# A change to a kernel

A Trainium2 kernel in raw Bass for eight cores. Each change is traced through the code before it is run; then its result is given, and at the end why.

## The inputs

From the reference program:

~~~python
kernel_name = 'mk_seq_postln_d1_jaxref_r8_8a362b'
~~~

The reference program's inputs, by name, type and shape, before any split over the cores:

~~~text
L0_attn_x: float32 [16, 512, 128]
L0_attn_Wq: float32 [128, 128]
L0_attn_bq: float32 [128]
L0_attn_Wk: float32 [128, 128]
L0_attn_bk: float32 [128]
L0_attn_Wv: float32 [128, 128]
L0_attn_bv: float32 [128]
L0_attn_Wo: float32 [128, 128]
L0_attn_bo: float32 [128]
L0_attn_Wks: float32 [128]
L0_attn_bks: float32 []
L0_ffn_gate_w: float32 [8, 128]
L0_ffn_w1: float32 [8, 128, 128]
L0_ffn_w2: float32 [8, 128, 128]
L0_ffn_w3: float32 [8, 128, 128]
L0_ffn_w1s: float32 [1, 128, 128]
L0_ffn_w2s: float32 [1, 128, 128]
L0_ffn_w3s: float32 [1, 128, 128]
~~~

## The kernel

This version passes the check below. Parts that the changes do not touch are left out, as marked.

~~~python
from contextlib import ExitStack
import numpy as np
import concourse.bass as bass
from concourse import mybir
ALU = mybir.AluOpType
ACT = mybir.ActivationFunctionType
F32 = mybir.dt.float32
BF16 = mybir.dt.bfloat16
F32R = mybir.dt.float32r
AX_X = mybir.AxisListType.X
CORES = 8
P = 128
BATCH, T, C = 16, 512, 128
SEQS = BATCH // CORES
HEADS = 16
HS = C // HEADS
KEEP = 64
QB = 64
NBLK = T // QB
NCAND = NBLK - 1
TURNS = SEQS * NBLK
EXPERTS = 8
NE = EXPERTS + 1
HIDDEN = 128
TILES = T // P
UNITS = 2
UT = SEQS * TILES // UNITS
UTOK = UT * P
SCALE = 1.0 / HS ** 0.5
EPS = 1e-5
MASKED = -1e30
KVS = 2 * C + 1
HALVES = 2
SLOTS = HEADS // HALVES
PAIRS = SLOTS // 2
GRP = 4
VW = C + HS
VRING = 3
KRING = 3
SHARED = EXPERTS
ORDER = [SHARED] + list(range(EXPERTS))
N_UP = UNITS * NE
BIG = -MASKED
CONST_PARTS = [("ident", P), ("before", P), ("seen", P), ("future", P), ("future0", P), ("minus_same", P),
               ("slot", KEEP), ("times", QB), ("lower8", EXPERTS * EXPERTS), ("head", SLOTS)]
def shape_constants():
    r = np.arange(P)[:, None]
    c = np.arange(P)[None, :]
    u = r % QB
# ... lines 50 to 62 left out
def post_ln_layer(nc, x, x_t, wq_t, bq, w_kvs, b_kvs, wo_t, bo, gate_t, w1, w3, w2, consts, out):
    gate_dram = nc.dram_tensor("gate_dram", (UNITS, EXPERTS, UTOK), F32, kind="Internal").ap()
    with ExitStack() as ctx:
        def sb(name, shape, dt=F32):
            return ctx.enter_context(nc.sbuf_tensor(name, shape, dt))
        def bank(name):
            return ctx.enter_context(nc.psum_tensor(name, [P, 512], F32))
        def sem(name):
            return ctx.enter_context(nc.semaphore(name))
        table = sb("table", [P, sum(w for _, w in CONST_PARTS)])
        at, tables = 0, {}
# ... lines 74 to 81 left out
        minus_same_bf = sb("minus_same_bf", [P, P], BF16)
# ... lines 83 to 105 left out
        qbd_hl = sb("qbd_hl", [P, SEQS, NBLK, 2, SLOTS, QB], F32R)
        qbd_bf = sb("qbd_bf", [P, SEQS, NBLK, SLOTS, QB], BF16)
        kvs = sb("kvs", [P, SEQS, 2, KVS])
        vals = sb("vals", [P, SEQS, VRING, GRP * VW])
        kt_hi = sb("kt_hi", [P, SEQS, KRING, P], F32R)
        kt_lo = sb("kt_lo", [P, SEQS, KRING, P], F32R)
        kt_bf = sb("kt_bf", [P, SEQS, KRING, P], BF16)
# ... lines 113 to 120 left out
        probs = sb("probs", [P, 2, HEADS, QB])
# ... lines 122 to 133 left out
        x1t = xt_sb
        lmax = sb("lmax", [P, UT])
        lsub = sb("lsub", [P, UT, EXPERTS])
        lexp = sb("lexp", [P, UT, EXPERTS])
        lsum = sb("lsum", [P, UT])
        linv = sb("linv", [P, UT])
        score = sb("score", [P, UT, EXPERTS])
        better = sb("better", [P, UT, EXPERTS, EXPERTS])
        equal = sb("equal", [P, UT, EXPERTS, EXPERTS])
        rank8 = sb("rank8", [P, UT, EXPERTS])
        gate = sb("gate", [P, UT, EXPERTS])
        gate_rows = sb("gate_rows", [EXPERTS, UTOK])
        gate_b = [sb("gate_b", [P, EXPERTS, UTOK]),
                  qbd_bf[:].rearrange("p s k j q -> p (s k j q)").bitcast(F32).rearrange("p (e t) -> p e t", e=EXPERTS)]
        n_in = 2 * NE * HIDDEN
        arrivals = gate_b[0][:].rearrange("p e t -> p (e t)")
        w_in = arrivals[:, 0:n_in].rearrange("p (w e h) -> p w e h", w=2, e=NE)
        xe = kvs[:].rearrange("p s k v -> p (s k v)")[:, 0:2 * UTOK].rearrange("p (b t) -> p b t", b=2)
        halves_of_x = q_hl[:].rearrange("p s k v q -> p s (k v q)").rearrange("p s (w t) -> p s w t", w=2)
        x_hi, x_lo = halves_of_x[:, :, 0, :], halves_of_x[:, :, 1, :]
        silu_g = probs[:, 0].rearrange("p h q -> p (h q)").rearrange("p (b t) -> p b t", t=UTOK)
        hid = probs[:, 1].rearrange("p h q -> p (h q)").rearrange("p (b t) -> p b t", t=UTOK)
        z2 = z1
        y_sb = xn_sb[:].rearrange("p s t c -> p (s t) c").rearrange("p (u j) c -> p u j c", j=UT)
        bank_a = [bank("bank_a0"), bank("bank_a1")]
        bank_b = [bank("bank_b0"), bank("bank_b1")]
        bank_kv = [bank("bank_kv0"), bank("bank_kv1")]
        bank_o = bank("bank_o")
        bank_m = bank("bank_m")
        wq_in, wkvs_in, bias_in, bo_in = sem("wq_in"), sem("wkvs_in"), sem("bias_in"), sem("bo_in")
        spread_bf_in, spread_hl_in = [sem("spread_bf_in0"), sem("spread_bf_in1")], [sem("spread_hl_in0"), sem("spread_hl_in1")]
        table_in, weights_in = sem("table_in"), sem("weights_in")
        xt_in = [sem(f"xt_in{s}") for s in range(SEQS)]
        xn_in = sem("xn_in")
        gate_out = sem("gate_out")
        gate_in = [[sem(f"gate_in{u}_{e}") for e in range(EXPERTS)] for u in range(UNITS)]
        y_out = sem("y_out")
        q_done, kv_done, tp_done, count_done = sem("q_done"), sem("kv_done"), sem("tp_done"), sem("count_done")
        a_done, b_done, o_done, y_done = sem("a_done"), sem("b_done"), sem("o_done"), sem("y_done")
        x1t_done, logit_done, gatet_done = sem("x1t_done"), sem("logit_done"), sem("gatet_done")
        g_done, u_done, ffn_done = sem("g_done"), sem("u_done"), sem("ffn_done")
        q_ready, kt_ready, exp_done = sem("q_ready"), sem("kt_ready"), sem("exp_done")
        qlo_ready, maxmask_ready = sem("qlo_ready"), sem("maxmask_ready")
        bq_row_ready, bq_done, bq_ready = sem("bq_row_ready"), sem("bq_done"), sem("bq_ready")
        bq_in, qbd_zeroed, wq_ready, wkvs_ready = sem("bq_in"), sem("qbd_zeroed"), sem("wq_ready"), sem("wkvs_ready")
        bias_ready, bias_new_zeroed, bias_new_ready = sem("bias_ready"), sem("bias_new_zeroed"), sem("bias_new_ready")
        x1t_ready, lexp_ready, gate_rows_ready = sem("x1t_ready"), sem("lexp_ready"), sem("gate_rows_ready")
        silu_done, x_hi_ready, w_hi_ready = sem("silu_done"), sem("x_hi_ready"), sem("w_hi_ready")
        wo_in = sem("wo_in")
        tables_ready, ones_zeroed = sem("tables_ready"), sem("ones_zeroed")
        qbf_ready, qhi_ready, q_lo_done = sem("qbf_ready"), sem("qhi_ready"), sem("q_lo_done")
        kvs_ready, ties_done, beats_ready = sem("kvs_ready"), sem("ties_done"), sem("beats_ready")
        perm_ready, mask_ready, max_ready = sem("perm_ready"), sem("mask_ready"), sem("max_ready")
        rden_done, attn_ready, z1_ready = sem("rden_done"), sem("attn_ready"), sem("z1_ready")
        stats_done, mv_ready, x1_ready, shift_ready = sem("stats_done"), sem("mv_ready"), sem("x1_ready"), sem("shift_ready")
        gate_step, lsub_ready, gate_ready = sem("gate_step"), sem("lsub_ready"), sem("gate_ready")
        hid_ready, x_lo_ready = sem("hid_ready"), [sem("x_lo_ready0"), sem("x_lo_ready1")]
        z2_ready, stats2_done, mv2_ready, y_ready = sem("z2_ready"), sem("stats2_done"), sem("mv2_ready"), sem("y_ready")
        half_set, vals_zeroed = sem("half_set"), sem("vals_zeroed")
        kt_lo_ready, kt_hi_ready, vals_ready = sem("kt_lo_ready"), sem("kt_hi_ready"), sem("vals_ready")
        weighted, res_ready, w_lo_ready = sem("weighted"), sem("res_ready"), sem("w_lo_ready")
        var_done, rstd_ready = sem("var_done"), sem("rstd_ready")
        var2_done, rstd2_ready, xe_ready = sem("var2_done"), sem("rstd2_ready"), sem("xe_ready")
        N_WEIGHTS = 4
        HALF_ROWS = [slice(P // HALVES * g, P // HALVES * (g + 1)) for g in range(HALVES)]
        FIRST = 2
        SPREAD = 16 * SLOTS
        ZEROING = 3
        W_PIECE = NE // 3
        W_PIECES = [(w, slice(e, e + W_PIECE)) for w in range(2) for e in range(0, NE, W_PIECE)]
        W_HI_AT, W_LO_AT = 7, 8
        BY_POOL = (6,)
        def wait(eng, s, count):
            if count > 0:
                eng.wait_ge(s, count)
        def turn_of(i):
            return i % SEQS, i // SEQS
        def cand_of(k):
            return max(k, 1)
        def nth(s, c):
            return SEQS * (c - 1) + s + 1
        def by_head_dim(ap):
            return ap.rearrange("p (g s d) -> p g d s", g=HALVES, s=SLOTS)
        def in_rows(ap):
            return ap.rearrange("p (g d s) -> p g d s", g=HALVES, s=SLOTS)
        def slot_rows(h):
            return slice(h, P, SLOTS)
        def nth_tile(s, t):
            return SEQS * t + s + 1
        def place(s, t):
            half = TILES // UNITS
            return t // half, half * s + t % half
        def y_bank(s, t):
            return bank_o if (s, t) == (SEQS - 1, TILES - 1) else bank_m
        def mask_of(s, k):
            return mask0[:] if k == 0 else mask[:, s, k - 1, :]
        def banks_of(n):
            return bank_a if n % 2 == 0 else bank_b
        def x_of(n):
            return x1t[:, n // NE, :] if n % NE == 0 else xe[:, n % 2, :]
        block = ctx.enter_context(nc.Block())
        @block.sync
        def _(sp):
            sp.dma_start(xt_sb[:, 0, :], x_t[0]).then_inc(xt_in[0], 16)
            sp.dma_start(wkvs_in_sb[:], w_kvs).then_inc(wkvs_in, 16)
            sp.dma_start(table[:], consts).then_inc(table_in, 16)
            sp.dma_start(xt_sb[:, 1, :], x_t[1]).then_inc(xt_in[1], 16)
            for s in range(SEQS):
                sp.dma_start(xn_sb[:, s], x[s].rearrange("(t p) c -> p t c", p=P)).then_inc(xn_in, 16)
            sp.wait_ge(qbd_zeroed, ZEROING)
            for s in range(SEQS):
                sp.wait_ge(q_ready, s + 1)
                for h in range(SLOTS):
                    sp.dma_start(qbd_bf[slot_rows(h), s, FIRST:NBLK, h, :],
                                 q_bf[slot_rows(h), s, FIRST * QB:T].rearrange("p (k q) -> p k q", q=QB)
                                 ).then_inc(spread_bf_in[s], 16)
                sp.wait_ge(q_lo_done, s + 1)
                for h in range(SLOTS):
                    sp.dma_start(qbd_hl[slot_rows(h), s, FIRST:NBLK, :, h, :].rearrange("p k v q -> p (k v) q").bitcast(F32),
                                 q_hl[slot_rows(h), s, FIRST:NBLK].rearrange("p k v q -> p (k v) q").bitcast(F32)
                                 ).then_inc(spread_hl_in[s], 16)
            sp.dma_start(wo_sb[:], wo_t).then_inc(wo_in, 16)
            for dst, src in [(gate_w[:], gate_t), (w_in[:, 0], w1), (w_in[:, 1], w3), (w2_sb[:], w2)]:
                sp.dma_start(dst, src).then_inc(weights_in, 16)
            for u in range(UNITS):
                sp.wait_ge(gate_rows_ready, u + 1)
                sp.dma_start(gate_dram[u], gate_rows[:]).then_inc(gate_out, 16)
                sp.wait_ge(gate_out, 16 * u + 16)
                if u == 0:
                    sp.wait_ge(w_lo_ready, len(W_PIECES))
                else:
                    sp.wait_ge(a_done, HALVES * TURNS)
                for e in range(EXPERTS):
                    sp.dma_start(gate_b[u][:, e, :], gate_dram[u, e].partition_broadcast(P)).then_inc(gate_in[u][e], 16)
            half = TILES // UNITS
            for u in range(UNITS):
                sp.wait_ge(y_ready, u + 1)
                for s in range(SEQS):
                    sp.dma_start(out[s].rearrange("(t p) c -> p t c", p=P)[:, half * u:half * (u + 1), :],
                                 y_sb[:, u, half * s:half * (s + 1), :]).then_inc(y_out, 16)
            sp.wait_ge(y_out, 16 * UNITS * SEQS)
        @block.gpsimd
        def _(pool):
            pool.memset(minus_half[:], -0.5).then_inc(half_set, 1)
            pool.memset(eps[:], EPS).then_inc(half_set, 1)
            pool.memset(too_many[:], -(KEEP - 0.5) * BIG).then_inc(half_set, 1)
            pool.memset(vals[:], 0.0).then_inc(vals_zeroed, 1)
            pool.memset(qbd_hl[:, 0, FIRST:NBLK].bitcast(F32), 0.0).then_inc(qbd_zeroed, 1)
            pool.memset(qbd_hl[:, 1, FIRST:NBLK - 3].bitcast(F32), 0.0).then_inc(qbd_zeroed, 1)
            pool.wait_ge(half_set, 3)
            pool.wait_ge(vals_zeroed, 1)
            def spread_lo(s):
                shape = [P, FIRST, SLOTS, QB]
                pool.tensor_tensor(
                    qbd_hl[:, s, 0:FIRST, 1], q_hl[:, s, 0:FIRST, 1].unsqueeze(2).to_broadcast(shape),
                    tables["head"].unsqueeze(1).unsqueeze(3).to_broadcast(shape), ALU.mult).then_inc(qlo_ready, 1)
            def chosen(s, c):
                pool.wait_ge(beats_ready, nth(s, c))
                wait(pool, kv_done, nth(s, c) - 1 if c > 1 else s)
                pool.tensor_scalar(perm[:], tables["slot"], wins[:], None, ALU.is_equal).then_inc(perm_ready, 1)
            def max_less_mask(i):
                s, k = turn_of(i)
                if k > 0:
                    pool.wait_ge(mask_ready, nth(s, k))
                for g in range(HALVES):
                    pool.wait_ge(max_ready, HALVES * i + g + 1)
                    wait(pool, b_done, HALVES * (i - 2) + g + 1 if i > 1 else 0)
                    pool.tensor_tensor(maxmask[:, i % 2, g], rowmax[:, i % 2, g].unsqueeze(2).to_broadcast([P, PAIRS, P]),
                                       mask_of(s, k).unsqueeze(1).to_broadcast([P, PAIRS, P]), ALU.add).then_inc(maxmask_ready, 1)
            def spread_values(s, c):
                pool.wait_ge(kvs_ready, nth(s, c))
                wait(pool, o_done, SEQS * (c - VRING) + s + 1 if c > VRING else 0)
                pool.tensor_copy(
                    vals[:, s, c % VRING].rearrange("p (j w) -> p j w", w=VW)[:, :, 0:C].rearrange(
                        "p j (g m) -> p j g m", g=GRP)[:, :, :, 0:HS],
                    kvs[:, s, c % 2, C:2 * C].rearrange("p (g j i) -> p j g i", g=GRP, j=GRP)).then_inc(vals_ready, 1)
            def weigh(i):
                pool.wait_ge(exp_done, HALVES * i + 2)
                e = probs[0:QB, i % 2]
                pool.tensor_tensor(e, e, tables["times"][0:QB, :].unsqueeze(1).to_broadcast([QB, HEADS, QB]),
                                   ALU.mult).then_inc(weighted, 1)
            def inverse_deviation(u, sets, moments_ready, per_unit, added, ready):
                pool.wait_ge(moments_ready, per_unit * (u + 1))
                if sets == 0:
                    wait(pool, x1_ready, u)
                pool.tensor_tensor(var[:, sets], mv[:, sets, :, 1], eps[:], ALU.add).then_inc(added, 1)
                pool.wait_ge(added, u + 1)
                pool.tensor_tensor(rstd[:, sets], var[:, sets], minus_half[:], ALU.pow).then_inc(ready, 1)
            def scale_x(n):
                u, e = n // NE, n % NE
                if e == 0:
                    return
                pool.wait_ge(gate_in[u][ORDER[e]], 16)
                if n == 1:
                    pool.wait_ge(beats_ready, nth(SEQS - 1, NCAND))
                    pool.wait_ge(tp_done, nth(SEQS - 1, NCAND))
                wait(pool, x_lo_ready[n % 2], n // 2)
                pool.tensor_tensor(x_of(n), x1t[:, u, :], gate_b[u][:, ORDER[e], :], ALU.mult).then_inc(xe_ready, 1)
            def lower_x(n):
                pool.wait_ge(x_hi_ready, n + 1)
                pool.tensor_tensor(x_lo[:, n % 2, :], x_of(n), x_hi[:, n % 2, :], ALU.subtract).then_inc(x_lo_ready[n % 2], 1)
            pool.wait_ge(table_in, 16)
            def begin(s):
                pool.wait_ge(q_lo_done, s + 1)
                spread_lo(s)
                spread_values(s, 1)
            begin(0)
            for i in range(TURNS + 2):
# ... lines 342 to 373 left out
        def _(pe):
            def mm(out_, lhs, rhs, start=True, stop=True):
                return pe.matmul(out_, lhs, rhs, start=start, stop=stop, skip_group_check=True)
            m_read = [q_lo_done, 0]
            def use_bank_m(reader, count_after):
                wait(pe, *m_read)
                m_read[:] = reader, count_after
            def turn_bq():
                pe.wait_ge(bq_row_ready, 2)
                mm(bank_o[:, 0:1], bq_row[:], ones_row[:]).then_inc(bq_done, 1)
            def queries(s):
                pe.wait_ge(xt_in[s], 16)
                use_bank_m(q_lo_done, s + 1)
                mm(bank_m[:], wq_sb[:], xt_sb[:, s, :]).then_inc(q_done, 1)
            def project(s, c):
                if c == 1:
                    pe.wait_ge(xt_in[s], 16)
                    mm(bank_kv[s][:, 0:KVS], xt_sb[:, s, 0:P], wkvs_sb[:]).then_inc(kv_done, 1)
                    return
                pe.wait_ge(mask_ready, nth(s, c - 1))
                mm(bank_kv[s][KEEP:P, 0:KVS], xt_sb[:, s, QB * c:QB * (c + 1)], wkvs_sb[:])
                pe.wait_ge(perm_ready, nth(s, c - 1))
                mm(bank_kv[s][0:KEEP, 0:KVS], perm[:], kvs[:, s, (c - 1) % 2, :]).then_inc(kv_done, 1)
            def turn(s, c):
                pe.wait_ge(kvs_ready, nth(s, c))
                pe.transpose(bank_kv[s][:, 3 * P:4 * P], kvs[:, s, c % 2, 2 * C:KVS].to_broadcast([P, P]), ident)
                use_bank_m(kt_lo_ready, nth(s, c))
                pe.transpose(bank_m[:, 0:P], kvs[:, s, c % 2, 0:C], ident).then_inc(tp_done, 1)
            def count(s, c):
                pe.wait_ge(beats_ready, nth(s, c))
                mm(bank_kv[s][:, 3 * P:4 * P], seen_bf[:], beats[:], stop=False)
                mm(bank_kv[s][:, 3 * P:4 * P], ident_bf[:], future_bf[:], start=False).then_inc(count_done, 1)
            def logits_a(i):
                s, k = turn_of(i)
                c = cand_of(k)
                if k < FIRST:
                    pe.wait_ge(qbf_ready, s + 1)
                else:
                    pe.wait_ge(spread_bf_in[s], SPREAD)
                pe.wait_ge(kt_ready, nth(s, c))
                if k > 0:
                    pe.wait_ge(mask_ready, nth(s, k))
                for g in range(HALVES):
                    wait(pe, max_ready, HALVES * (i - 1) + g + 1 if i else 0)
                    rows = HALF_ROWS[g]
                    mm(bank_a[g][:], minus_same_bf[rows, :], mask_of(s, k)[rows, :].unsqueeze(1).to_broadcast([P // HALVES, PAIRS, P]),
                       stop=False)
                for p in range(PAIRS):
                    for g in range(HALVES):
                        rows = HALF_ROWS[g]
                        last = mm(bank_a[g][:, p * P:(p + 1) * P],
                                  qbd_bf[rows, s, k, 2 * p:2 * p + 2, :].rearrange("p h q -> p (h q)"),
                                  kt_bf[rows, s, c % KRING, :], start=False, stop=p == PAIRS - 1)
                        if p == PAIRS - 1:
                            last.then_inc(a_done, 1)
            def logits_b(i):
                s, k = turn_of(i)
                c = cand_of(k)
                if k < FIRST:
                    pe.wait_ge(qhi_ready, s + 1)
                    pe.wait_ge(qlo_ready, s + 1)
                else:
                    pe.wait_ge(spread_hl_in[s], SPREAD)
                pe.wait_ge(kt_lo_ready, nth(s, c))
                for n, (k_, v) in enumerate(((kt_hi, 0), (kt_hi, 1), (kt_lo, 0))):
                    for g in range(HALVES):
                        if n == 0:
                            wait(pe, exp_done, HALVES * (i - 1) + g + 1 if i else 0)
                        rows = HALF_ROWS[g]
                        mm(bank_b[g][:], k_[rows, s, c % KRING, :], qbd_hl[rows, s, k, v].rearrange("p h q -> p (h q)"),
                           start=n == 0, stop=False)
                for g in range(HALVES):
                    pe.wait_ge(maxmask_ready, HALVES * i + g + 1)
                    for p in range(PAIRS):
                        last = mm(bank_b[g][:, p * P:(p + 1) * P],
                                  maxmask[:, i % 2, g, p], negid_bf[:],
                                  start=False, stop=p == PAIRS - 1)
                    last.then_inc(b_done, 1)
            def values(i):
                s, k = turn_of(i)
                c = cand_of(k)
                wait(pe, attn_ready, i)
                pe.wait_ge(vals_ready, nth(s, c))
                pe.wait_ge(exp_done, HALVES * i + 2)
                if k == 0:
                    pe.wait_ge(weighted, s + 1)
                for col in range(2):
                    for j in range(GRP):
                        for g in range(GRP):
                            rows = slice(32 * g, 32 * g + 32)
                            lhs = ones_head[:, j, :] if col else vals[:, s, c % VRING, C * j + 32 * g:C * j + 32 * g + 32]
                            last = mm(bank_o[rows, QB * col:QB * (col + 1)], lhs, probs[:, i % 2, GRP * g + j, :],
                                      start=col == 0 and j == 0, stop=j == GRP - 1)
                last.then_inc(o_done, 1)
            def project_out(s, t):
                n = nth_tile(s, t)
                pe.wait_ge(attn_ready, SEQS * (2 * t + 1) + s + 1)
                if n == 1:
                    pe.wait_ge(wo_in, 16)
                if n < SEQS * TILES:
                    use_bank_m(z1_ready, n)
                mm(y_bank(s, t)[:, 0:C], attn[:, s].rearrange("p k q -> p (k q)"), wo_sb[:]).then_inc(y_done, 1)
            def turn_x1(u):
                pe.wait_ge(x1_ready, u + 1)
                use_bank_m(x1t_ready, u + 1)
                for t in range(UT):
                    last = pe.transpose(bank_m[:, t * P:(t + 1) * P], x1[:, u, t, :], ident)
                last.then_inc(x1t_done, 1)
            def gate_logits(u):
                use_bank_m(lsub_ready, u + 1)
                for t in range(UT):
                    last = mm(bank_m[:, EXPERTS * t:EXPERTS * (t + 1)], x1t[:, u, t * P:(t + 1) * P], gate_w[:])
                last.then_inc(logit_done, 1)
            def turn_gates(u):
                pe.wait_ge(gate_ready, u + 1)
                use_bank_m(gate_rows_ready, u + 1)
                for t in range(UT):
                    last = pe.transpose(bank_m[0:EXPERTS, t * P:(t + 1) * P], gate[:, t, :], ident)
                last.then_inc(gatet_done, 1)
            def up(n):
                e = ORDER[n % NE]
                if n == 0:
                    pe.wait_ge(max_ready, HALVES * TURNS)
                    pe.wait_ge(w_lo_ready, len(W_PIECES))
                elif n == 1:
                    pe.wait_ge(exp_done, HALVES * TURNS)
                else:
                    pe.wait_ge(hid_ready, n - 1)
                pe.wait_ge(x_lo_ready[n % 2], n // 2 + 1)
                hi, lo = x_hi[:, n % 2, :], x_lo[:, n % 2, :]
                for w, (bank_, done) in enumerate(zip(banks_of(n), (g_done, u_done))):
                    mm(bank_[:], w_hi[:, w, e, :], hi, stop=False)
                    mm(bank_[:], w_hi[:, w, e, :], lo, start=False, stop=False)
                    mm(bank_[:], w_lo[:, w, e, :], hi, start=False).then_inc(done, 1)
            def down(n):
                u, e = n // NE, n % NE
                pe.wait_ge(hid_ready, n + 1)
                if e == 0:
                    pe.wait_ge(mask_ready, nth(SEQS - 1, NCAND))
                    pe.wait_ge(kt_lo_ready, nth(SEQS - 1, NCAND))
                for t in range(UT):
                    last = mm(bank_kv[u][:, t * C:(t + 1) * C], hid[:, n % 2, t * P:(t + 1) * P], w2_sb[:, ORDER[e], :],
                              start=e == 0 and t == 0, stop=e == NE - 1)
                if e == NE - 1:
                    last.then_inc(ffn_done, 1)
            turn_bq()
            pe.wait_ge(wq_ready, 1)
            queries(0)
            pe.wait_ge(wkvs_ready, 2)
            for s in range(SEQS):
                project(s, 1)
            pe.wait_ge(table_in, 16)
            turn(0, 1)
            pe.wait_ge(tables_ready, 1)
            for i in range(TURNS + 2):
                s, k = turn_of(i)
                s1, k1 = turn_of(i - 1)
                if 1 <= i and k1 + 2 <= NCAND:
                    turn(s1, k1 + 2)
                if i < TURNS:
                    logits_a(i)
                if i == 0:
                    queries(1)
                if i < TURNS and k < NCAND:
                    count(s, k + 1)
                if i == 13:
                    gate_logits(0)
                if 1 <= i <= TURNS:
                    logits_b(i - 1)
                if i >= 4 and turn_of(i - 4)[1] % 2 == 1:
                    project_out(turn_of(i - 4)[0], turn_of(i - 4)[1] // 2)
                if i == 14:
                    turn_gates(0)
                if i == 0:
                    turn(1, 1)
                if i < TURNS and k + 2 <= NCAND:
                    project(s, k + 2)
                if i == TURNS:
                    up(0)
                if i >= 2:
                    values(i - 2)
# ... lines 555 to 570 left out
        def _(act):
            act.dma_start(bq_in_row[:], bq.rearrange("c o -> o c")).then_inc(bq_in, 16)
            act.dma_start(wq_in_sb[:], wq_t).then_inc(wq_in, 16)
            act.dma_start(bias_k_in[:], b_kvs[:, 0:C].to_broadcast([P, C])).then_inc(bias_in, 16)
            act.dma_start(bias_all[:, C:KVS], b_kvs[:, C:KVS].to_broadcast([P, KVS - C])).then_inc(bias_in, 16)
            act.dma_start(bo_sb[:], bo.to_broadcast([P, C])).then_inc(bo_in, 16)
            act.wait_ge(half_set, 3)
            act.activation(warm[:], eps[:], ACT.Exp)
# ... lines 579 to 584 left out
            def queries(s):
                act.wait_ge(q_done, s + 1)
                act.activation(q_bf[:, s], bank_m[:], ACT.Identity, bias=bq_sb[:])
                act.activation(q_hl[:, s, :, 0, :], bank_m[:].rearrange("p (k q) -> p k q", q=QB), ACT.Identity,
                               bias=bq_sb[:]).then_inc(q_ready, 1)
            def keys(s, c):
                act.wait_ge(tp_done, nth(s, c))
                if c > KRING:
                    act.wait_ge(b_done, HALVES * (SEQS * (c - KRING) + s + 1))
                act.activation(kt_hi[:, s, c % KRING, :], bank_m[:, 0:P], ACT.Copy).then_inc(kt_hi_ready, 1)
                act.activation(kt_bf[:, s, c % KRING, :], bank_m[:, 0:P], ACT.Copy).then_inc(kt_ready, 1)
            def masks(s, c):
                act.wait_ge(count_done, nth(s, c))
                act.activation(mask[:, s, c - 1, :], bank_kv[s][:, 3 * P:4 * P], ACT.Relu, bias=too_many[:],
                               scale=BIG).then_inc(mask_ready, 1)
            def exps(i, g):
                act.wait_ge(b_done, HALVES * i + g + 1)
                act.activation(probs[:, i % 2, SLOTS * g:SLOTS * (g + 1)].rearrange("p h q -> p (h q)"),
                               bank_b[g][:], ACT.Exp, scale=SCALE).then_inc(exp_done, 1)
            def norm1(u):
                act.wait_ge(shift_ready, u + 1)
                act.wait_ge(rstd_ready, u + 1)
                for t in range(UT):
                    last = act.activation(x1[:, u, t, :], z1[:, u, t, :], ACT.Identity, bias=shift[:, t:t + 1],
                                          scale=rstd[:, 0, t:t + 1])
                last.then_inc(x1_ready, 1)
            def copy_x1t(u):
                act.wait_ge(x1t_done, u + 1)
                act.wait_ge(kv_done, nth(SEQS - 1, NCAND))
                act.activation(x1t[:, u], bank_m[:], ACT.Copy).then_inc(x1t_ready, 1)
            def exp_gates(u):
                act.wait_ge(lsub_ready, u + 1)
                act.activation(lexp[:], lsub[:], ACT.Exp).then_inc(lexp_ready, 1)
            def copy_gates(u):
                act.wait_ge(gatet_done, u + 1)
                wait(act, gate_out, 16 * u)
                act.activation(gate_rows[:], bank_m[0:EXPERTS, :], ACT.Copy).then_inc(gate_rows_ready, 1)
            def upper_x(n):
                if n < 2:
                    act.wait_ge(qhi_ready, SEQS)
                    act.wait_ge(qlo_ready, SEQS)
                    act.wait_ge(spread_hl_in[n], SPREAD)
                    act.wait_ge(b_done, HALVES * SEQS * FIRST)
                wait(act, u_done, n - 1)
                if n % NE:
                    act.wait_ge(xe_ready, n - n // NE)
                else:
                    act.wait_ge(x1t_ready, n // NE + 1)
                act.activation(x_hi[:, n % 2, :], x_of(n), ACT.Copy).then_inc(x_hi_ready, 1)
            def silu(n):
                act.wait_ge(g_done, n + 1)
                if n < 2:
                    act.wait_ge(o_done, TURNS - 1)
                wait(act, hid_ready, n - 1)
                act.activation(silu_g[:, n % 2], banks_of(n)[0][:], ACT.Silu).then_inc(silu_done, 1)
            queries(0)
# ... lines 641 to 680 left out
        def _(dve):
# ... lines 682 to 686 left out
            dve.tensor_copy(in_rows(bq_row[:]), by_head_dim(bq_in_row[:])).then_inc(bq_row_ready, 1)
            dve.memset(qbd_hl[:, 1, NBLK - 3:NBLK].bitcast(F32), 0.0).then_inc(qbd_zeroed, 1)
            dve.wait_ge(bq_done, 1)
            dve.tensor_copy(bq_sb[:], bank_o[:, 0:1]).then_inc(bq_ready, 1)
# ... lines 691 to 698 left out
            dve.tensor_copy(minus_same_bf[:], tables["minus_same"])
            dve.tensor_scalar(mask0[:], tables["future0"], BIG, None, ALU.mult).then_inc(tables_ready, 1)
            def spread(from_, to, done):
                shape = [P, FIRST, SLOTS, QB]
                dve.tensor_tensor(to, from_.unsqueeze(2).to_broadcast(shape),
                                  tables["head"].unsqueeze(1).unsqueeze(3).to_broadcast(shape), ALU.mult).then_inc(done, 1)
            def spread_bf(s):
                spread(q_bf[:, s, 0:FIRST * QB].rearrange("p (k q) -> p k q", q=QB), qbd_bf[:, s, 0:FIRST], qbf_ready)
            def spread_hi(s):
                spread(q_hl[:, s, 0:FIRST, 0], qbd_hl[:, s, 0:FIRST, 0], qhi_ready)
            def split_q(s):
                dve.wait_ge(q_ready, s + 1)
                dve.scalar_tensor_tensor(q_hl[:, s, :, 1, :], bank_m[:].rearrange("p (k q) -> p k q", q=QB), bq_sb[:],
                                         q_hl[:, s, :, 0, :], ALU.add, ALU.subtract).then_inc(q_lo_done, 1)
            def split_keys(s, c):
                dve.wait_ge(kt_hi_ready, nth(s, c))
                dve.wait_ge(kt_ready, nth(s, c))
                dve.tensor_tensor(kt_lo[:, s, c % KRING, :], bank_m[:, 0:P], kt_hi[:, s, c % KRING, :],
                                  ALU.subtract).then_inc(kt_lo_ready, 1)
            def candidates(s, c):
                dve.wait_ge(kv_done, nth(s, c))
                if c > 2:
                    dve.wait_ge(vals_ready, nth(s, c - 2))
                bias = bias_all if c == 1 else bias_new
                if c == 2 and s == 0:
                    dve.wait_ge(bias_new_ready, 1)
                dve.tensor_tensor(kvs[:, s, c % 2, :], bank_kv[s][:, 0:KVS], bias[:], ALU.add).then_inc(kvs_ready, 1)
            def ranks(s, c):
                dve.wait_ge(tp_done, nth(s, c))
                own = kvs[:, s, c % 2, 2 * C:KVS]
                others = bank_kv[s][:, 3 * P:4 * P]
                dve.scalar_tensor_tensor(ties[:], others, own, tables["before"], ALU.is_equal, ALU.mult).then_inc(ties_done, 1)
                dve.wait_ge(ties_done, nth(s, c))
                wait(dve, count_done, nth(s, c) - 1)
                wait(dve, perm_ready, min(nth(s, c) - 1, SEQS * (NCAND - 1)))
                dve.scalar_tensor_tensor(beats[:], others, own, ties[:], ALU.is_lt, ALU.add,
                                         accum_out=wins[:]).then_inc(beats_ready, 1)
            def maxima(i):
                wait(dve, maxmask_ready, HALVES * (i - 1))
                for g in range(HALVES):
                    dve.wait_ge(a_done, HALVES * i + g + 1)
                    dve.tensor_reduce(rowmax[:, i % 2, g], bank_a[g][:].rearrange("p (a j) -> p a j", a=PAIRS),
                                      AX_X, ALU.max).then_inc(max_ready, 1)
            def normalise(i):
                s, k = turn_of(i)
                dve.wait_ge(o_done, i + 1)
                dve.reciprocal(rden[:], bank_o[:, QB:2 * QB]).then_inc(rden_done, 1)
                dve.wait_ge(rden_done, i + 1)
                if k >= 2 and k % 2 == 0:
                    dve.wait_ge(y_done, nth_tile(s, k // 2 - 1))
                dve.tensor_tensor(attn[:, s, k % 2, :], bank_o[:, 0:QB], rden[:], ALU.mult).then_inc(attn_ready, 1)
            def residual(s, t):
                u, j = place(s, t)
                n = nth_tile(s, t)
                dve.wait_ge(y_done, n)
                if t == 0:
                    dve.wait_ge(res_ready, s + 1)
                dve.tensor_tensor(z1[:, u, j, :], y_bank(s, t)[:, 0:C], xn_sb[:, s, t, :], ALU.add).then_inc(z1_ready, 1)
            def tile_moments(s, t):
                u, j = place(s, t)
                n = nth_tile(s, t)
                dve.wait_ge(z1_ready, n)
                if s == 0 and t == TILES // UNITS:
                    dve.wait_ge(shift_ready, 1)
                dve.bn_stats(stats[:, 0, j, :], z1[:, u, j, :]).then_inc(stats_done, 1)
                dve.wait_ge(stats_done, n)
                dve.bn_aggr(mv[:, 0, j, :], stats[:, 0, j, :]).then_inc(mv_ready, 1)
            def shift1(u):
                dve.wait_ge(rstd_ready, u + 1)
                wait(dve, x1_ready, u)
                dve.scalar_tensor_tensor(shift[:], mv[:, 0, :, 0], -1.0, rstd[:, 0], ALU.mult, ALU.mult).then_inc(shift_ready, 1)
            def norm2_moments(u):
                dve.wait_ge(ffn_done, u + 1)
                dve.tensor_tensor(z2[:, u], bank_kv[u][:].rearrange("p (t c) -> p t c", c=C), x1[:, u], ALU.add).then_inc(z2_ready, 1)
                dve.wait_ge(z2_ready, u + 1)
                for t in range(UT):
                    dve.bn_stats(stats[:, 1, t, :], z2[:, u, t, :]).then_inc(stats2_done, 1)
                dve.wait_ge(stats2_done, UT * (u + 1))
                for t in range(UT):
                    last = dve.bn_aggr(mv[:, 1, t, :], stats[:, 1, t, :])
                last.then_inc(mv2_ready, 1)
            def norm2(u):
                dve.wait_ge(rstd2_ready, u + 1)
                for t in range(UT):
                    last = dve.tensor_scalar(y_sb[:, u, t, :], z2[:, u, t, :], mv[:, 1, t, 0:1], rstd[:, 1, t:t + 1],
                                             ALU.subtract, ALU.mult)
                last.then_inc(y_ready, 1)
            over_e = [P, UT, EXPERTS]
            over_ee = [P, UT, EXPERTS, EXPERTS]
            GATE_STEPS = 9
            def gates_shift(u):
                logits = bank_m[:, 0:UT * EXPERTS].rearrange("p (t e) -> p t e", e=EXPERTS)
                dve.wait_ge(logit_done, u + 1)
                dve.tensor_reduce(lmax[:], logits, AX_X, ALU.max).then_inc(gate_step, 1)
                dve.wait_ge(gate_step, GATE_STEPS * u + 1)
                dve.tensor_tensor(lsub[:], logits, lmax[:].unsqueeze(2).to_broadcast(over_e),
                                  ALU.subtract).then_inc(lsub_ready, 1)
            def gate_chain(u, ins, at_):
                ins.then_inc(gate_step, 1)
                dve.wait_ge(gate_step, GATE_STEPS * u + at_)
            def pairs_of_scores():
                return score[:].unsqueeze(2).to_broadcast(over_ee), score[:].unsqueeze(3).to_broadcast(over_ee)
            def gates_softmax(u):
                dve.wait_ge(lexp_ready, u + 1)
                gate_chain(u, dve.tensor_reduce(lsum[:], lexp[:], AX_X, ALU.add), 2)
                gate_chain(u, dve.reciprocal(linv[:], lsum[:]), 3)
                gate_chain(u, dve.tensor_tensor(score[:], lexp[:], linv[:].unsqueeze(2).to_broadcast(over_e), ALU.mult), 4)
                other, own = pairs_of_scores()
                gate_chain(u, dve.tensor_tensor(equal[:], other, own, ALU.is_equal), 5)
                ee = equal[:].rearrange("p t e f -> p t (e f)")
                gate_chain(u, dve.tensor_tensor(ee, ee, tables["lower8"].unsqueeze(1).to_broadcast(
                    [P, UT, EXPERTS ** 2]), ALU.mult), 6)
            def gates_choose(u):
                other, own = pairs_of_scores()
                gate_chain(u, dve.tensor_tensor(better[:], other, own, ALU.is_gt), 7)
                gate_chain(u, dve.tensor_tensor(better[:], better[:], equal[:], ALU.add), 8)
                gate_chain(u, dve.tensor_reduce(rank8[:], better[:], AX_X, ALU.add), 9)
                dve.scalar_tensor_tensor(gate[:], rank8[:], 1.5, score[:], ALU.is_lt, ALU.mult).then_inc(gate_ready, 1)
            def lower_x(n):
                dve.wait_ge(x_hi_ready, n + 1)
                dve.tensor_tensor(x_lo[:, n % 2, :], x_of(n), x_hi[:, n % 2, :], ALU.subtract).then_inc(x_lo_ready[n % 2], 1)
            def hidden(n):
                dve.wait_ge(silu_done, n + 1)
                dve.wait_ge(u_done, n + 1)
                dve.tensor_tensor(hid[:, n % 2, :], silu_g[:, n % 2], banks_of(n)[1][:], ALU.mult).then_inc(hid_ready, 1)
# ... lines 824 to 888 left out
def kernel(**inputs):
# ... lines 890 to 909 left out
    for core in range(CORES):
# ... lines 911 to 913 left out
    args = [nc.dram_tensor(n, v.shape, mybir.dt.from_np(v.dtype), kind="ExternalInput").ap() for n, v in maps[0].items()]
    args.append(nc.dram_tensor("out_y", (SEQS, T, C), F32, kind="ExternalOutput").ap())
# ... lines 916 to 919 left out
~~~

## The check

Each version is built for the chip and then run in the instruction-level simulator with its race detector on. The run must end, and the outputs must be finite and agree with the reference within bounds. A version can fail by a data race, a semaphore race, a deadlock, NaN or inf, wrong values, a read of memory that it has not written, or a refusal by the build. The simulator fills memory that was never written with NaN and refuses most reads of bytes that still belong to an earlier tile. The race detector takes semaphore waits and drains, with what follows from them, as order. Queue order serves between TensorE's matmuls and transposes, except in the row-tile case below; on another engine it does not order a compute instruction's write after an earlier compute instruction's read, whatever the distance. It also counts as data races, when nothing orders them, two engines on one PSUM bank and 32-partition quadrant, reads included; two matmuls from different row tiles of one tiling mode into one bank and quadrant; and two Pool instructions in which different Q7 cores both read or both write the same 16 partitions, the cores being counted from each operand's start partition. A wait on an engine's compute instruction covers its earlier compute instructions. Most reads of SBUF or PSUM bytes last written under another tensor's name are refused, padding included.

## Change 1, to the kernel above

~~~diff
--- before.py
+++ after.py
@@ -31,9 +31,10 @@
 MASKED = -1e30
 KVS = 2 * C + 1
 HALVES = 2
-SLOTS = HEADS // HALVES
-PAIRS = SLOTS // 2
 GRP = 4
+SLOTS = HEADS // GRP
+PER_BANK = HEADS // HALVES
+PAIRS = PER_BANK // 2
 VW = C + HS
 VRING = 3
 KRING = 3
@@ -143,12 +144,11 @@
         rank8 = sb("rank8", [P, UT, EXPERTS])
         gate = sb("gate", [P, UT, EXPERTS])
         gate_rows = sb("gate_rows", [EXPERTS, UTOK])
-        gate_b = [sb("gate_b", [P, EXPERTS, UTOK]),
-                  qbd_bf[:].rearrange("p s k j q -> p (s k j q)").bitcast(F32).rearrange("p (e t) -> p e t", e=EXPERTS)]
+        gate_b = [sb("gate_b0", [P, EXPERTS, UTOK]), sb("gate_b1", [P, EXPERTS, UTOK])]
         n_in = 2 * NE * HIDDEN
         arrivals = gate_b[0][:].rearrange("p e t -> p (e t)")
         w_in = arrivals[:, 0:n_in].rearrange("p (w e h) -> p w e h", w=2, e=NE)
-        xe = kvs[:].rearrange("p s k v -> p (s k v)")[:, 0:2 * UTOK].rearrange("p (b t) -> p b t", b=2)
+        xe = sb("xe", [P, 2, UTOK])
         halves_of_x = q_hl[:].rearrange("p s k v q -> p s (k v q)").rearrange("p s (w t) -> p s w t", w=2)
         x_hi, x_lo = halves_of_x[:, :, 0, :], halves_of_x[:, :, 1, :]
         silu_g = probs[:, 0].rearrange("p h q -> p (h q)").rearrange("p (b t) -> p b t", t=UTOK)
@@ -195,7 +195,8 @@
         var_done, rstd_ready = sem("var_done"), sem("rstd_ready")
         var2_done, rstd2_ready, xe_ready = sem("var2_done"), sem("rstd2_ready"), sem("xe_ready")
         N_WEIGHTS = 4
-        HALF_ROWS = [slice(P // HALVES * g, P // HALVES * (g + 1)) for g in range(HALVES)]
+        GROUP = P // GRP
+        GROUP_ROWS = [slice(GROUP * g, GROUP * (g + 1)) for g in range(GRP)]
         FIRST = 2
         SPREAD = 16 * SLOTS
         ZEROING = 3
@@ -213,9 +214,9 @@
         def nth(s, c):
             return SEQS * (c - 1) + s + 1
         def by_head_dim(ap):
-            return ap.rearrange("p (g s d) -> p g d s", g=HALVES, s=SLOTS)
+            return ap.rearrange("p (g s d) -> p g d s", g=GRP, s=SLOTS)
         def in_rows(ap):
-            return ap.rearrange("p (g d s) -> p g d s", g=HALVES, s=SLOTS)
+            return ap.rearrange("p (g d s) -> p g d s", g=GRP, s=SLOTS)
         def slot_rows(h):
             return slice(h, P, SLOTS)
         def nth_tile(s, t):
@@ -261,8 +262,6 @@
                 sp.wait_ge(gate_out, 16 * u + 16)
                 if u == 0:
                     sp.wait_ge(w_lo_ready, len(W_PIECES))
-                else:
-                    sp.wait_ge(a_done, HALVES * TURNS)
                 for e in range(EXPERTS):
                     sp.dma_start(gate_b[u][:, e, :], gate_dram[u, e].partition_broadcast(P)).then_inc(gate_in[u][e], 16)
             half = TILES // UNITS
@@ -324,9 +323,6 @@
                 if e == 0:
                     return
                 pool.wait_ge(gate_in[u][ORDER[e]], 16)
-                if n == 1:
-                    pool.wait_ge(beats_ready, nth(SEQS - 1, NCAND))
-                    pool.wait_ge(tp_done, nth(SEQS - 1, NCAND))
                 wait(pool, x_lo_ready[n % 2], n // 2)
                 pool.tensor_tensor(x_of(n), x1t[:, u, :], gate_b[u][:, ORDER[e], :], ALU.mult).then_inc(xe_ready, 1)
             def lower_x(n):
@@ -403,45 +399,57 @@
                 pe.wait_ge(beats_ready, nth(s, c))
                 mm(bank_kv[s][:, 3 * P:4 * P], seen_bf[:], beats[:], stop=False)
                 mm(bank_kv[s][:, 3 * P:4 * P], ident_bf[:], future_bf[:], start=False).then_inc(count_done, 1)
-            def logits_a(i):
+            def ready_for_a(i):
                 s, k = turn_of(i)
-                c = cand_of(k)
                 if k < FIRST:
                     pe.wait_ge(qbf_ready, s + 1)
                 else:
                     pe.wait_ge(spread_bf_in[s], SPREAD)
-                pe.wait_ge(kt_ready, nth(s, c))
+                pe.wait_ge(kt_ready, nth(s, cand_of(k)))
                 if k > 0:
                     pe.wait_ge(mask_ready, nth(s, k))
-                for g in range(HALVES):
-                    wait(pe, max_ready, HALVES * (i - 1) + g + 1 if i else 0)
-                    rows = HALF_ROWS[g]
-                    mm(bank_a[g][:], minus_same_bf[rows, :], mask_of(s, k)[rows, :].unsqueeze(1).to_broadcast([P // HALVES, PAIRS, P]),
-                       stop=False)
-                for p in range(PAIRS):
-                    for g in range(HALVES):
-                        rows = HALF_ROWS[g]
-                        last = mm(bank_a[g][:, p * P:(p + 1) * P],
-                                  qbd_bf[rows, s, k, 2 * p:2 * p + 2, :].rearrange("p h q -> p (h q)"),
-                                  kt_bf[rows, s, c % KRING, :], start=False, stop=p == PAIRS - 1)
-                        if p == PAIRS - 1:
-                            last.then_inc(a_done, 1)
-            def logits_b(i):
+                wait(pe, max_ready, HALVES * i)
+            def ready_for_b(i):
                 s, k = turn_of(i)
-                c = cand_of(k)
                 if k < FIRST:
                     pe.wait_ge(qhi_ready, s + 1)
                     pe.wait_ge(qlo_ready, s + 1)
                 else:
                     pe.wait_ge(spread_hl_in[s], SPREAD)
-                pe.wait_ge(kt_lo_ready, nth(s, c))
-                for n, (k_, v) in enumerate(((kt_hi, 0), (kt_hi, 1), (kt_lo, 0))):
-                    for g in range(HALVES):
-                        if n == 0:
-                            wait(pe, exp_done, HALVES * (i - 1) + g + 1 if i else 0)
-                        rows = HALF_ROWS[g]
-                        mm(bank_b[g][:], k_[rows, s, c % KRING, :], qbd_hl[rows, s, k, v].rearrange("p h q -> p (h q)"),
-                           start=n == 0, stop=False)
+                pe.wait_ge(kt_lo_ready, nth(s, cand_of(k)))
+                wait(pe, exp_done, HALVES * i)
+            def step_a(i, g, n, first):
+                s, k = turn_of(i)
+                rows, half = GROUP_ROWS[g], g // 2
+                if n == 0:
+                    return mm(bank_a[half][:], minus_same_bf[rows, :], mask_of(s, k)[rows, :].unsqueeze(1).to_broadcast([GROUP, PAIRS, P]),
+                              start=first, stop=False)
+                p = n - 1
+                at_ = P * (2 * (g % 2) + p)
+                return mm(bank_a[half][:, at_:at_ + P], qbd_bf[rows, s, k, 2 * p:2 * p + 2, :].rearrange("p h q -> p (h q)"),
+                          kt_bf[rows, s, cand_of(k) % KRING, :], start=False, stop=not first)
+            def step_b(i, g, n, first):
+                s, k = turn_of(i)
+                rows, half = GROUP_ROWS[g], g // 2
+                k_, v = ((kt_hi, 0), (kt_hi, 1), (kt_lo, 0))[n]
+                return mm(bank_b[half][:, SLOTS * QB * (g % 2):SLOTS * QB * (g % 2 + 1)], k_[rows, s, cand_of(k) % KRING, :],
+                          qbd_hl[rows, s, k, v].rearrange("p h q -> p (h q)"), start=first and n == 0, stop=False)
+            def logits(a, b):
+                if a is not None:
+                    ready_for_a(a)
+                if b is not None:
+                    ready_for_b(b)
+                for first, of_b, of_a in ((True, (0, 2), (1, 3)), (False, (1, 3), (0, 2))):
+                    for n in range(3):
+                        for g in of_b:
+                            if b is not None:
+                                step_b(b, g, n, first)
+                        for g in of_a:
+                            if a is not None:
+                                last = step_a(a, g, n, first)
+                                if n == 2 and not first:
+                                    last.then_inc(a_done, 1)
+            def subtract_maxima(i):
                 for g in range(HALVES):
                     pe.wait_ge(maxmask_ready, HALVES * i + g + 1)
                     for p in range(PAIRS):
@@ -530,8 +538,8 @@
                 s1, k1 = turn_of(i - 1)
                 if 1 <= i and k1 + 2 <= NCAND:
                     turn(s1, k1 + 2)
-                if i < TURNS:
-                    logits_a(i)
+                if i <= TURNS:
+                    logits(i if i < TURNS else None, i - 1 if i else None)
                 if i == 0:
                     queries(1)
                 if i < TURNS and k < NCAND:
@@ -539,7 +547,7 @@
                 if i == 13:
                     gate_logits(0)
                 if 1 <= i <= TURNS:
-                    logits_b(i - 1)
+                    subtract_maxima(i - 1)
                 if i >= 4 and turn_of(i - 4)[1] % 2 == 1:
                     project_out(turn_of(i - 4)[0], turn_of(i - 4)[1] // 2)
                 if i == 14:
@@ -599,7 +607,7 @@
                                scale=BIG).then_inc(mask_ready, 1)
             def exps(i, g):
                 act.wait_ge(b_done, HALVES * i + g + 1)
-                act.activation(probs[:, i % 2, SLOTS * g:SLOTS * (g + 1)].rearrange("p h q -> p (h q)"),
+                act.activation(probs[:, i % 2, PER_BANK * g:PER_BANK * (g + 1)].rearrange("p h q -> p (h q)"),
                                bank_b[g][:], ACT.Exp, scale=SCALE).then_inc(exp_done, 1)
             def norm1(u):
                 act.wait_ge(shift_ready, u + 1)
~~~

### Trace

**Step 1. The diff in order.**
- Constants: `SLOTS` goes 8 to 4, `PER_BANK` is 8, `PAIRS` stays 4. Halved: `qbd_hl`, `qbd_bf`, the "head" part of `table`.
- `gate_b[1]` and `xe` become own tensors instead of views of `qbd_bf` and `kvs`.
- `HALF_ROWS` (2 x 64 rows) becomes `GROUP_ROWS` (4 x 32 rows).
- `by_head_dim`, `in_rows`: g=4, s=4, d=8.
- SP loses the `a_done` wait before the u=1 gate loads; Pool `scale_x` loses waits on `beats_ready` and `tp_done`.
- PE: `logits_a`/`logits_b` become `ready_for_*`, `step_*`, `logits` and `subtract_maxima`; banks `bank_a`, `bank_b`; semaphores `a_done`, `max_ready`, `exp_done`.
- PE loop: `logits(i, i-1)` runs before `count`; `subtract_maxima(i-1)` takes the old place of `logits_b`.
- `exps`: slice width `PER_BANK`.

**Step 2. Layout.** Row = 32g + 4d + s, head = 4g + s. `slot_rows(h)` = `slice(h, P, 4)` gives 32 rows per DMA, and four DMAs per sequence bring `spread_bf_in[s]` to 64 = `SPREAD` = 16 x 4. The destination `[32, 6, 64]` matches the source. The contents of "head" come from `shape_constants`, partly left out; its declared width does follow `SLOTS`. No mismatch appears in printed lines.

**Step 3. Space and new tensors.** `qbd_hl` goes from 65536 to 32768 bytes per partition, `qbd_bf` from 16384 to 8192. `gate_b1` adds 16384 and `xe` 4096. The net is a saving of 20480 bytes, so no space question arises. `gate_b1` is written by the SP DMAs and read by Pool after `gate_in[u][e]` reaches 16. `xe` slot n % 2 is written in `scale_x` and read after `xe_ready`; it is rewritten after `x_lo_ready[n % 2]` reaches n // 2, which means `lower_x(n-2)` has finished. `lower_x` itself waited for `x_hi_ready`, so the Activation read is covered too.

**Step 4. Do the removed waits guard anything else?** `a_done >= HALVES * TURNS` protected `qbd_bf` from the gate load; `gate_b1` no longer overlays it. The `beats_ready`/`tp_done` pair protected `kvs`; `xe` no longer overlays it. For u=0 the `w_lo_ready` wait remains, protecting `w_in` inside `gate_b0`. Closed.

**Step 5. Mask sum with 32 rows.** Formerly one 64-row matmul per bank supplied the mask term. Now `step_a(..., n=0)` uses rows 32g to 32g+31, and groups 0 and 1 both write all of `bank_a[0]`. Together they cover rows 0 to 63, the old set; groups 2 and 3 cover 64 to 127 in `bank_a[1]`. The arithmetic is the same sum, provided both partial sums are actually added.

**Step 6. Columns and flags.** For g=1, `at_` is 256 and 384; for g=0, 0 and 128. Each left operand gives 2 x 64 = 128 output rows and the moving operand 128 columns, so it fits. In `bank_b`, group 0 writes columns 0:256 with `start` on n=0, which clears the whole bank's bits; group 1 writes 256:512 with `start=False`, overwriting where bits are clear. In `bank_a`, `start` is on group 1 n=0 over all 512 columns, then group 0 adds. By program order the values come out right. The heads per bank stay 8, as `exps` slices.

**Step 7. Counts.** `a_done` is raised at n=2 in the second phase by g=0 then g=2, two per turn, as `maxima` expects (`HALVES * i + g + 1`). `max_ready >= 2i` and `exp_done >= 2i` equal the old second-half bounds. For b = i-1, `exp_done >= 2(i-1)` asks for the exps of turn i-2, whose `b_done` came from `subtract_maxima(i-2)` in the preceding iteration. At i=1, `ready_for_a(1)` needs `qbf_ready` 2, which needs `queries(1)`, issued at i=0. The printed lines show no cycle; the DVE and Activation loops are left out.

**Step 8. Row tiles and banks.** Which row tile writes which bank, and when? Tile row position follows the operand's start partition: g=0,1,2,3 gives rows 0, 32, 64, 96, all legal starts by the Trainium skill's TensorE page. The loop is
`for first, of_b, of_a in ((True, (0, 2), (1, 3)), (False, (1, 3), (0, 2))):`

Inside one phase each bank has one row tile: phase 1 puts tile 0 on `bank_b[0]`, 2 on `bank_b[1]`, 1 on `bank_a[0]`, 3 on `bank_a[1]`. Phase 2 puts tile 1 on `bank_b[0]`, 3 on `bank_b[1]`, 0 on `bank_a[0]`, 2 on `bank_a[1]`. Inside a phase there is no clash.

What lies between the phases? First trip, i=0: `logits(0, None)`, so only `step_a` runs. The queue is:
- g=1 n=0, g=3 n=0, g=1 n=1, g=3 n=1, g=1 n=2, g=3 n=2;
- then g=0 n=0, g=2 n=0, and so on.

Matmul g=1 n=2 writes `bank_a[0]` columns 384:512 from row tile 32. Two instructions later g=0 n=0 writes all of `bank_a[0]` from row tile 0. Both have 32 rows and 128 output partitions, so it is one tiling mode, the same bank and all four quadrants. Between them stands no `wait_ge`, no semaphore increment and no drain; `ready_for_a` waits only before phase 1, and `a_done` is raised only in phase 2.

**Step 9. Does queue order close it?** The Trainium skill's PSUM page states that different row tiles cannot access one PSUM bank at the same time and that software must synchronise them; two such writes in one bank and quadrant raise the collision. Its TensorE page says matmuls in distinct row groups start about 4 ns apart and run concurrently; it also says they start and end in program order, but that does not keep them from overlapping. The check accepts queue order between TensorE's matmuls and transposes except across row tiles of one tiling mode into one bank and quadrant. Nothing else orders this pair, so it is open.

**Step 10. A middle trip.** At i=5, phase 1 ends with b g=0 n=2 (256 columns, `bank_b[0]`), b g=2, a g=1 (128 columns, `bank_a[0]`), a g=3. Phase 2 begins with b g=1 n=0 into `bank_b[0]`. Its predecessor in row tile 32 is the shorter a g=1 n=2, so tile order says nothing about tile 0's longer write. The `bank_a[0]` pair repeats, g=1 then g=0. At i=16 only `bank_b` is left, with the same crossing.

**Step 11. The former arrangement.** There the 64-row matmuls on rows 0:64 always wrote `bank_a[0]` and `bank_b[0]`, and those on rows 64:128 the others, so no two row tiles of that mode shared a bank. The fault is therefore new with the four groups. `subtract_maxima` uses all 128 rows, another tiling mode, after `maxmask_ready`.

**Step 12. Forecast.** Layout, counts, flags and new buffers hold on the printed lines. The hand-over of each bank from one row tile to another between phases has no ordering, on every turn from i=0. That is an unordered pair into one bank and quadrant, expected to be reported as a data race before any values are compared.

Verdict before the run: it fails with a data race (chance of passing: 6 in 100).

### Result

The version failed with a data race.

~~~text
PsumBankConflict: PSUM bank conflict (core 0): PE WRITE(bank_a0) and the earlier PE WRITE(bank_a0) both use PSUM bank 0, partitions 0-31, and nothing orders them: the earlier instruction is PE instruction #11 and engine PE is only synchronized with PE instructions through #6. PSUM collision: two Tensor Engine matmuls from different row tiles (stationary operands at SBUF partitions 32 and 0, tiling mode 32x128) write the same PSUM bank quadrant (partitions 0-127 and 0-127) without ordering. The PE array runs different row tiles of one tiling mode concurrently; on trn2 this is NRT error 1004 (PSUM_COLLISION) at 4 or more fp32 columns per matmul and silently wrong sums at 1-2 columns.
Prior Instruction I-418 :  PE Matmult out=[dt.float32@bank_a0_set+384:[[512, 128], [1, 128]]] in=[dt.bfloat16@kt_bf_set+24704:[[768, 32], [1, 128]], dt.bfloat16@qbd_bf_set+131200:[[4096, 32], [1, 128]]] start_tensor_calc=False stop_tensor_calc=False tile_size=(32, 128) tile_position=(32, 0) 
Current Instruction I-420 :  PE Matmult out=[dt.float32@bank_a0_set:[[512, 128], [1, 512]]] in=[dt.bfloat16@mask0_set:[[128, 32], [0, 4], [1, 128]], dt.bfloat16@minus_same_bf_set:[[128, 32], [1, 128]]] start_tensor_calc=False stop_tensor_calc=False tile_size=(32, 128) tile_position=(0, 0) 
~~~

## Trying a fix

Steps 8 and 9 found this fault: #11 (I-418) is g=1, n=2, row tile 32, `bank_a0` columns 384:512; I-420 is g=0, n=0, row tile 0. The repair needs one completion wait between phases, covering `bank_b` too, including i=16, as step 10 requires.

~~~diff
--- before.py
+++ after.py
@@ -194,4 +194,5 @@
         weighted, res_ready, w_lo_ready = sem("weighted"), sem("res_ready"), sem("w_lo_ready")
         var_done, rstd_ready = sem("var_done"), sem("rstd_ready")
+        phase_done = sem("phase_done")
         var2_done, rstd2_ready, xe_ready = sem("var2_done"), sem("rstd2_ready"), sem("xe_ready")
         N_WEIGHTS = 4
@@ -440,9 +441,12 @@
                 if b is not None:
                     ready_for_b(b)
+                trip = a if a is not None else b + 1
                 for first, of_b, of_a in ((True, (0, 2), (1, 3)), (False, (1, 3), (0, 2))):
+                    if not first:
+                        pe.wait_ge(phase_done, trip + 1)
                     for n in range(3):
                         for g in of_b:
                             if b is not None:
-                                step_b(b, g, n, first)
+                                last = step_b(b, g, n, first)
                         for g in of_a:
                             if a is not None:
@@ -450,4 +454,6 @@
                                 if n == 2 and not first:
                                     last.then_inc(a_done, 1)
+                    if first:
+                        last.then_inc(phase_done, 1)
             def subtract_maxima(i):
                 for g in range(HALVES):
~~~

The last matmul of phase 1 raises `phase_done` once per trip, and a wait on it covers the earlier ones, so both banks pairs change row tile in order. Counts run 1 to 17; at i=16, `b + 1` gives 16 and the wait 17. The increment precedes its wait in the PE stream, so no cycle arises. Across trips `max_ready` and `exp_done` hold. The remaining risk is a fault hidden in left-out loops, such as the earlier place of the `bank_b` work. Chance of passing: 85 in 100.

The patched version passed the check.

The pass confirms that waiting for phase 1 of each trip to complete cures the fault in the simulator; the patched version was not run on a chip. It gives up the overlap between phases and keeps the four row groups. The first phase-2 step on `bank_b[0]` also waits for the other banks. Separate increments and waits per bank in `logits` would let each hand-over wait only through the last phase-1 matmul of its own bank, which covers the matmuls before it; that form was not run.

## Why change 1 failed

The deciding rule stands in the message and on the Trainium skill's PSUM page: different row tiles of one tiling mode may not write one bank and quadrant unless software orders them. Before the change, `HALF_ROWS` gave each `bank_a` and `bank_b` bank a single row tile in these loops. A chip would be harmed too: the page measured error 1004 at four or more fp32 columns per matmul, and these write 128 to 512.

The trace in hindsight. Step 8 decided it by naming the very pair before the run, and step 9 rightly refused program order as a closing reason.

Step 3 is false by a little: "The net is a saving of 20480 bytes" omits the "head" columns of `table`, which shrink from 8 to 4 fp32, 16 bytes. The printed shapes give 20496; nothing turned on it.

Steps 2 and 7 rested partly on left-out lines (`shape_constants`, the DVE and Activation loops). The patched version keeps the layout, flags, new buffers and loop order, and its pass settles those doubts as far as the check goes. The `bank_b` crossing of step 10 was never reported by itself; the same wait covers it.

To carry over. When a change splits matmuls into smaller row tiles, list for each PSUM bank and quadrant which row tile writes it in order, and see that a completion wait or an explicit drain, an existing one or a new one, orders the writes wherever the row tile changes within one tiling mode. Program order on the Tensor Engine is neither.
